# A change to a kernel

A Trainium2 kernel in raw Bass. Each change is traced through the code before it is run; then its result is given, and at the end why.

## The inputs

The reference program's inputs, by name, type and shape:

~~~text
x: float32 [64, 128, 256]
ctx_1024: float32 [64, 128, 256]
L0_attn_Wq: float32 [256, 1024]
L0_attn_bq: float32 [1024]
L0_attn_Wk: float32 [256, 1024]
L0_attn_Wv: float32 [256, 1024]
L0_attn_Wproj: float32 [1024, 256]
L0_attn_bproj: float32 [256]
L0_attn_Wr: float32 [256, 160]
L0_attn_br: float32 [160]
L0_attn_b_nd: float32 [10, 256]
L0_xattn_Wq: float32 [256, 256]
L0_xattn_Wk: float32 [256, 256]
L0_xattn_Wv: float32 [256, 256]
L0_xattn_Wo: float32 [256, 256]
L0_ffn_w_gate: float32 [8, 256]
L0_ffn_w_fc: float32 [8, 128, 256]
L0_ffn_w_proj: float32 [8, 256, 128]
~~~

## The kernel

This version passes the check below. Parts that the changes do not touch are left out, as marked.

~~~python
from contextlib import ExitStack
import concourse.bass as bass
from concourse import mybir
F32 = mybir.dt.float32
F32R = mybir.dt.float32r
U32 = mybir.dt.uint32
ALU = mybir.AluOpType
ACT = mybir.ActivationFunctionType
P = 128
BIG = 1.0e9
EPS = 1e-5
FILL = [
    ([("VX", 0, -1), ("Q", 1, 0)], [("K", 1, 0)]),
    ([("V", 1, 0)], [("WO", 0, -2)]),
    ([("Q", 2, 0)], [("K", 2, 0), ("LN2", 0, -2)]),
    ([("X2T", 0, -2), ("V", 2, 0)], [("Q", 3, 0)]),
    ([("K", 3, 0), ("RT", 0, -2)], [("V", 3, 0)]),
    ([("GATE", 0, -2)], [("XS", 0, 1), ("GT", 0, -2)]),
    ([("R", 0, 1), ("R", 1, 1)], [("C", 0, 1), ("C", 1, 1), ("R", 2, 1)]),
    ([("C", 2, 1), ("C", 3, 1), ("R", 3, 1)], [("C", 4, 1), ("C", 5, 1)]),
    ([("C", 6, 1), ("C", 7, 1)], [("X1C", 0, -1)]),
    ([("CS", 0, 0), ("WP", 0, 0)], []),
    ([("FC", 0, -2), ("FC", 1, -2)], [("FC", 2, -2), ("FC", 3, -2), ("LN1", 0, 0)]),
    ([("GB", 0, -2)], [("X1T", 0, 0), ("GB", 1, -2)]),
    ([("MO", 0, -2)], [("Q", 0, 1)]),
    ([("GB", 2, -2), ("MO", 1, -2)], [("K", 0, 1)]),
    ([("GB", 3, -2), ("MO", 2, -2)], [("V", 0, 1), ("MO", 3, -2)]),
    ([("QX", 0, 0)], [("LN3", 0, -2), ("KX", 0, 0)]),
]
SLOTS = len(FILL)
BANKED = {"Q": 4, "K": 4, "V": 4, "R": 4, "C": 8, "WP": 1, "X1T": 1, "QX": 1, "KX": 1, "VX": 1,
          "WO": 1, "X2T": 1, "RT": 1, "GT": 1, "FC": 4, "GB": 4}
BANK_ORDER = [it for a, b in FILL for it in a + b if it[0] in BANKED]
BANK = {(w, n): j % 2 for j, (w, n, _) in enumerate(BANK_ORDER)}
def decoder_kernel(nc, x, x_t, ctx_t, wq, bq, wk, wv, wproj, bproj, wr, br, b_rev,
                   xwq_t, xwk_t, xwv_t, xwo_t, wg_t, wfc_t, wpj_t, consts, out):
    B, T, E = x.shape
    NG = B // 2
    HD = wq.shape[1]
    H = 16
    DQ = HD // H
    NB = b_rev.shape[0]
    NE, I = wfc_t.shape[1], wfc_t.shape[2]
    XD = E // H
    KC = E // P
    N2 = 2 * T
    RW = 4 * NB
    R3 = 3 * RW
    ROW = 4 * T + T
    assert T == P and E == 2 * P and DQ == 64 and XD == 16 and I == P and NE == 8 and R3 <= P
    scratch = nc.dram_tensor("bias_scratch", [8, T * ROW], F32, kind="Internal").ap()
    with ExitStack() as es:
        def sb(name, cols, dt=F32, parts=P):
            return es.enter_context(nc.sbuf_tensor(name, [parts, cols], dt))
        def ps(name):
            return es.enter_context(nc.psum_tensor(name, [P, 512], F32))
        def sem(name):
            return es.enter_context(nc.semaphore(name))
        def pair(name, cols):
            return sb(name + "_hi", cols, F32R), sb(name + "_lo", cols, F32R)
# ... lines 61 to 65 left out
        wp_s = sb("wp_s", (HD // P) * E)
# ... lines 67 to 81 left out
        at = sb("at", 8 * N2)
# ... lines 83 to 90 left out
        xn = sb("xn", 2 * E)
# ... lines 92 to 96 left out
        x1 = sb("x1", 2 * E)
        x1_old = sb("x1_old", 2 * E)
        x1_t = pair("x1_t", KC * N2)
        qx = sb("qx", KC * N2)
        kx = [sb(f"kx{j}", KC * N2) for j in range(2)]
        vx = sb("vx", 2 * H * 2 * XD)
        ax = sb("ax", KC * N2)
        x2 = sb("x2", 2 * E)
        x2_t = pair("x2_t", KC * N2)
        logit = sb("logit", 2 * NE)
# ... lines 107 to 110 left out
        gate = sb("gate", 2 * NE)
        gate2 = sb("gate2", 2 * NE)
        g_t = (sb("g_t_hi", N2, F32R, NE), sb("g_t_lo", N2, F32R, NE))
        hg = pair("hg", 2 * N2)
        S = [ps("ps_s0"), ps("ps_s1")]
        TP = [ps("ps_t0"), ps("ps_t1")]
        AV = ps("ps_av")
        FB = [ps("ps_f0"), ps("ps_f1")]
        MOB = ps("ps_mo")
        pe = {w: sem(f"pe_{w}") for w in list(BANKED) + ["MO"]}
        ev = {w: sem(f"ev_{w}") for w in list(BANKED) + ["MO"]}
        scores = {h: sem(f"scores_{h}") for h in "AB"}
        masked = {h: sem(f"masked_{h}") for h in "AB"}
        exped = {h: sem(f"exped_{h}") for h in "AB"}
        inved = {h: sem(f"inved_{h}") for h in "AB"}
        normed = {h: sem(f"normed_{h}") for h in "AB"}
        turned = {h: sem(f"turned_{h}") for h in "AB"}
        prob_out = {h: sem(f"prob_out_{h}") for h in "AB"}
        summed = {h: sem(f"summed_{h}") for h in "AB"}
        av_out = {h: sem(f"av_out_{h}") for h in "AB"}
        x_split, x_split_lo = sem("x_split"), sem("x_split_lo")
        c_split, c_split_lo = sem("c_split"), sem("c_split_lo")
# ... lines 133 to 136 left out
        rstd_ready = [sem(f"rstd_ready{n}") for n in (1, 2, 3)]
        ln_done = [sem(f"ln_done{n}") for n in (1, 2, 3)]
        tops_ready, gexp_ready, gate_ready = sem("tops_ready"), sem("gexp_ready"), sem("gate_ready")
        gate_copied = sem("gate_copied")
        h_hi, h_lo = sem("h_hi"), sem("h_lo")
        ld_xt, ld_xn, ld_ct, st_out = sem("ld_xt"), sem("ld_xn"), sem("ld_ct"), sem("st_out")
        bias_w = [sem(f"bias_w{k}") for k in range(8)]
        bias_r = [sem(f"bias_r{k}") for k in range(8)]
# ... lines 145 to 153 left out
        eps_added = [sem(f"eps_added{n}") for n in (1, 2, 3)]
        def live(g):
            return not isinstance(g, int) or 0 <= g < NG
        def need(eng, s, value):
            if not isinstance(value, int) or value > 0:
                eng.wait_ge(s, value)
        def passed(eng, mark):
            eng.sem_inc(mark, 1)
        def heads_at(i, k):
            if k >= SLOTS:
                i, k = i + 1, k - SLOTS
            if k < 0:
                i, k = i - 1, k + SLOTS
            g = i if k < 8 else i - 1
            return ("A" if k < 8 else "B", g, k % 8) if live(g) else None
        def heads_before(i, k, d):
            k -= d
            while True:
                got = heads_at(i, k)
                if got or not isinstance(i, int):
                    return got
                k -= 8
                if 16 * i + k < 0:
                    return None
                while k < 0:
                    i, k = i - 1, k + SLOTS
        def rounds(eng, one_round):
            for i in (-1, 0, 1, 2):
                one_round(i)
            with eng.Fori(3, NG - 1) as i:
                one_round(i)
            for i in (NG - 1, NG, NG + 1):
                one_round(i)
        wq_d = wq.rearrange("(k p) n -> p k n", p=P)
        wk_d = wk.rearrange("(k p) n -> p k n", p=P)
        wv_d = wv.rearrange("(k p) n -> p k n", p=P)
        split_w = [
            (wq_d, wq_s, KC * HD, -1.0 / 8.0),
            (wk_d, wk_s, KC * HD, 1.0),
            (wv_d, wv_s, KC * HD, 1.0),
            (wr, wr_s, KC * 4 * R3, 1.0),
# ... lines 195 to 200 left out
        ]
        stages = [at[:, 0:2048], qkv[:, 0:2048]]
        NW = len(split_w)
        x_g = x.rearrange("(g s) t e -> g t s e", s=2)
        out_g = out.rearrange("(g s) t e -> g t s e", s=2)
        xt_g = x_t.rearrange("(k p) (g n) -> g p k n", p=P, n=N2)
        ct_g = ctx_t.rearrange("(k p) (g n) -> g p k n", p=P, n=N2)
        block = es.enter_context(nc.Block())
        @block.sync
        def _(sp):
            for n, (src, _, cols, _) in enumerate(split_w):
                if n >= 2:
                    sp.wait_ge(w_lo, n - 1)
                if src is wr:
                    for d in range(3):
                        for k in range(KC):
                            dst = stages[n % 2][:, k * 4 * R3:(k + 1) * 4 * R3].rearrange("p (b d n) -> p b d n", b=4, d=3)
                            sp.dma_start(dst[:, :, d, :], wr[k * P:(k + 1) * P, :].rearrange("p (b n) -> p b n", b=4)
                                         ).then_inc(ld_w[n % 2], 16)
                else:
                    dst = stages[n % 2][:, 0:cols]
                    if len(src.shape) == 3:
                        dst = dst.rearrange("p (k n) -> p k n", k=KC)
                    sp.dma_start(dst, src).then_inc(ld_w[n % 2], 16)
                if n == 0:
                    sp.dma_start(const[:, :], consts[:, :]).then_inc(ld_c[19], 16)
                    sp.dma_start(wp_s[:, :].rearrange("p (c n) -> p c n", n=E),
                                 wproj.rearrange("(c p) n -> p c n", p=P)).then_inc(ld_c[0], 16)
                    sp.dma_start(wo_s[:, :].rearrange("p (c n) -> p c n", n=E),
# ... lines 230 to 235 left out
                    for d in range(3):
                        for h in range(4):
                            sp.dma_start(c_s[0][d * RW + h * NB:d * RW + (h + 1) * NB, h * T:(h + 1) * T],
                                         b_rev[:, :]).then_inc(ld_c[7 + 4 * d + h], 16)
                    for k in range(8):
                        sp.dma_start(scratch[k, :].rearrange("(t w) -> t w", w=ROW)[:, 4 * T:ROW],
                                     c_s[1][:, 0:T]).then_inc(pad_w, 16)
            def one_round(i):
                for k in range(SLOTS):
                    if k == 0 and live(i):
                        need(sp, ev["WP"], i)
                        sp.dma_start(xn[:, :].rearrange("p (s e) -> p s e", s=2), x_g[i]).then_inc(ld_xn, 16)
                    if k == 0 and live(i + 1):
                        need(sp, c_split, i)
                        need(sp, c_split_lo, i)
                        sp.dma_start(raw[:, :].rearrange("p (k n) -> p k n", k=KC), xt_g[i + 1]).then_inc(ld_xt, 16)
                    if k == 6 and live(i):
                        need(sp, x_split, i + 2 if live(i + 1) else NG)
                        need(sp, x_split_lo, i + 2 if live(i + 1) else NG)
                        sp.dma_start(raw[:, :].rearrange("p (k n) -> p k n", k=KC), ct_g[i]).then_inc(ld_ct, 16)
                    for what, n, off in FILL[k][0] + FILL[k][1]:
                        if what == "C" and live(i + off):
                            need(sp, ev["C"], 8 * (i + off) + n + 1)
                            passed(sp, sp_passed)
                            need(sp, bias_r[n], 16 * (i + off))
                            if isinstance(i, int) and i + off == 0 and n == 0:
                                sp.wait_ge(pad_w, 128)
                            sp.dma_start(scratch[n, :].rearrange("(t w) -> t w", w=ROW)[:, 0:4 * T],
                                         c_s[n % 2][:, :]).then_inc(bias_w[n], 16)
                    g, m = (i, k + 4) if k < 4 else (i + 1, k - 12)
                    if (k < 4 or k >= 12) and live(g):
                        sp.wait_ge(bias_w[m], 16 * (g + 1))
                        passed(sp, sp_passed)
                        need(sp, masked["A"], 32 * g + 4 * (m - 4) + 4)
                        sp.dma_start(bias[m % 4][:, :],
                                     scratch[m, T - 1:T - 1 + T * (ROW - 1)].rearrange("(t w) -> t w", w=ROW - 1)[:, 0:4 * T]
                                     ).then_inc(bias_r[m], 16)
                    if k == 15 and live(i - 2):
                        need(sp, ln_done[2], i - 1)
                        sp.dma_start(out_g[i - 2], x2[:, :].rearrange("p (s e) -> p s e", s=2)).then_inc(st_out, 16)
            rounds(sp, one_round)
            sp.wait_ge(st_out, 16 * NG)
        @block.tensor
        def _(te):
            te.wait_ge(w_lo, NW)
            te.wait_ge(const_dve, 6)
            te.wait_ge(const_pool, 5)
            te.wait_ge(ld_c[19], 16)
            te.wait_ge(ld_c[0], 16)
            te.wait_ge(ld_c[1], 16)
            users = [None, None]
            def free_bank(i, what, n):
                b = BANK[(what, n)]
                if users[b] is not None:
                    w, m, g = users[b]
                    need(te, ev[w], BANKED[w] * g + m + 1)
                return FB[b]
            def three(out_ap, stationary, moving, first, last):
                nc.tensor.matmul(out_ap, stationary(0), moving(0), start=first, stop=False)
                nc.tensor.matmul(out_ap, stationary(0), moving(1), start=False, stop=False)
                return nc.tensor.matmul(out_ap, stationary(1), moving(0), start=False, stop=last)
            def k3(t, k, n):
                return t[:, k * n:(k + 1) * n]
            def item(i, what, n, off):
                g = i + off
                if not live(g):
                    return
                if what == "MO":
                    te.wait_ge(h_hi, 4 * g + n + 1)
                    te.wait_ge(h_lo, 4 * g + n + 1)
                    if n == 0:
                        need(te, ev["MO"], g)
                    for e in range(2):
                        for s in range(2):
                            for a, b in ((0, 0), (0, 1), (1, 0)):
                                last = nc.tensor.matmul(
                                    MOB[:, s * E:(s + 1) * E], hg[a][:, e * N2 + s * T:e * N2 + (s + 1) * T],
                                    k3(wpj_s[b], 2 * n + e, E), start=(n == 0 and e == 0 and s == 0 and a == 0 and b == 0),
                                    stop=(n == 3 and e == 1 and a == 1), skip_group_check=True)
                    last.then_inc(pe["MO"], 1)
                    return
                if what not in BANKED:
                    return
                F = free_bank(i, what, n)
                if what in "QK":
                    if n == 0:
                        te.wait_ge(x_split_lo, g + 1)
                    w = wq_s if what == "Q" else wk_s
                    for j in range(2):
                        c = 2 * n + j
                        for k in range(KC):
                            last = three(F[:, j * N2:(j + 1) * N2],
                                         lambda a: w[a][:, k * HD + c * P:k * HD + (c + 1) * P],
                                         lambda a: k3(xt[a], k, N2), k == 0, k == KC - 1)
                elif what == "V":
                    for s in range(2):
# ... lines 332 to 335 left out
                elif what == "R":
                    te.wait_ge(x_split_lo, g + 1)
                    for k in range(KC):
                        last = three(F[0:R3, 0:N2],
                                     lambda a: wr_s[a][:, (k * 4 + n) * R3:(k * 4 + n + 1) * R3],
                                     lambda a: k3(xt[a], k, N2), k == 0, k == KC - 1)
                elif what == "C":
                    hb, s = n // 2, n % 2
                    te.wait_ge(ev_rs, 4 * g + hb + 1)
                    last = nc.tensor.matmul(F[:, :], r_st[hb % 2][0:R3, s * T:(s + 1) * T], toep[0:R3, :],
                                            start=True, stop=True)
                elif what == "WP":
                    te.wait_ge(av_out["A"], 8 * g + 8)
                    for s in range(2):
                        for c in range(8):
                            last = nc.tensor.matmul(F[:, s * E:(s + 1) * E], at[:, c * N2 + s * T:c * N2 + (s + 1) * T],
                                                    k3(wp_s, c, E), start=c == 0, stop=c == 7)
                elif what in ("X1T", "X2T"):
                    src, done = (x1, ln_done[0]) if what == "X1T" else (x2, ln_done[1])
                    te.wait_ge(done, g + 1)
                    for k in range(KC):
                        for s in range(2):
                            last = nc.tensor.transpose(F[:, k * N2 + s * T:k * N2 + (s + 1) * T],
                                                       src[:, s * E + k * P:s * E + (k + 1) * P], ident[:, :])
                elif what in ("QX", "KX"):
                    if what == "QX":
                        te.wait_ge(ev["X1T"], g + 1)
                    else:
                        te.wait_ge(c_split_lo, g + 1)
                    w, mov = (xwq_s, x1_t) if what == "QX" else (xwk_s, ct)
                    for c in range(KC):
                        for k in range(KC):
                            last = three(F[:, c * N2:(c + 1) * N2],
                                         lambda a: w[a][:, k * E + c * P:k * E + (c + 1) * P],
                                         lambda a: k3(mov[a], k, N2), k == 0, k == KC - 1)
                elif what == "VX":
                    te.wait_ge(c_split_lo, g + 1)
                    for s in range(2):
                        for k in range(KC):
                            last = three(F[:, s * E:(s + 1) * E],
                                         lambda a: ct[a][:, k * N2 + s * T:k * N2 + (s + 1) * T],
                                         lambda a: k3(xwv_s[a], k, E), k == 0, k == KC - 1)
                elif what == "WO":
                    te.wait_ge(av_out["B"], 8 * g + 8)
                    for s in range(2):
                        for c in range(KC):
                            last = nc.tensor.matmul(F[:, s * E:(s + 1) * E], ax[:, c * N2 + s * T:c * N2 + (s + 1) * T],
                                                    k3(wo_s, c, E), start=c == 0, stop=c == KC - 1)
                elif what == "RT":
                    te.wait_ge(ev["X2T"], g + 1)
                    for s in range(2):
                        for k in range(KC):
# ... lines 388 to 394 left out
                elif what == "GB":
                    te.wait_ge(ev["GT"], g + 1)
                    for e in range(2):
                        nc.tensor.matmul(F[:, e * N2:(e + 1) * N2], one_r[:, 2 * n + e:2 * n + e + 1].to_broadcast([NE, P]), g_t[0][:, :], start=True, stop=False)
                        last = nc.tensor.matmul(F[:, e * N2:(e + 1) * N2], one_r[:, 2 * n + e:2 * n + e + 1].to_broadcast([NE, P]), g_t[1][:, :],
                                                start=False, stop=True)
                elif what == "FC":
                    for e in range(2):
                        for k in range(KC):
                            last = three(F[:, e * N2:(e + 1) * N2],
                                         lambda a: wfc_s[a][:, k * NE * I + (2 * n + e) * I:k * NE * I + (2 * n + e + 1) * I],
                                         lambda a: k3(x2_t[a], k, N2), k == 0, k == KC - 1)
                last.then_inc(pe[what], 1)
                users[BANK[(what, n)]] = (what, n, g)
            def score(i, k):
# ... lines 410 to 420 left out
                else:
                    te.wait_ge(ev["QX"], g + 1)
                    te.wait_ge(ev["KX"], g + 1)
                for h in range(4):
                    if kind == "A":
# ... lines 426 to 433 left out
            def turn(i, k):
                got = heads_at(i, k)
                if got is None:
                    return
                kind, g, m = got
                te.wait_ge(normed[kind], 8 * g + m + 1)
                back = heads_before(i, k, 2)
                if back:
                    need(te, prob_out[back[0]], 8 * back[1] + back[2] + 1)
                for h in range(4):
                    last = nc.tensor.transpose(TP[k % 2][:, h * T:(h + 1) * T], prob[k % 2][:, h * T:(h + 1) * T], ident[:, :])
                last.then_inc(turned[kind], 1)
            def weigh(i, k):
# ... lines 447 to 457 left out
                else:
                    te.wait_ge(ev["VX"], g + 1)
                for h in range(4):
                    rhs = prob_t[k % 2][:, h * T:(h + 1) * T]
# ... lines 462 to 471 left out
            def one_round(i):
                if not isinstance(i, int):
                    for what, n, off in BANK_ORDER[-2:]:
                        users[BANK[(what, n)]] = (what, n, i - 1 + off)
                for k in range(SLOTS):
                    score(i, k + 1)
                    for it in FILL[k][0]:
                        item(i, *it)
                    turn(i, k)
                    for it in FILL[k][1]:
                        item(i, *it)
                    weigh(i, k)
                if not isinstance(i, int):
                    for what, n, off in BANK_ORDER[-2:]:
                        users[BANK[(what, n)]] = (what, n, NG - 2 + off)
            rounds(te, one_round)
        @block.scalar
        def _(act):
            for n, (src, dst, cols, f) in enumerate(split_w):
                act.wait_ge(ld_w[n % 2], 16 * sum(3 * KC if split_w[j][0] is wr else 1 for j in range(n % 2, n + 1, 2)))
                nc.scalar.activation(dst[0][:, 0:cols], stages[n % 2][:, 0:cols], ACT.Copy, scale=f).then_inc(w_hi, 1)
            act.wait_ge(const_dve, 6)
# ... lines 494 to 497 left out
            def item(i, what, n, off):
# ... lines 499 to 501 left out
                F = FB[BANK[(what, n)]] if what in BANKED else None
                if what == "Q":
                    act.wait_ge(pe["Q"], 4 * g + n + 1)
                    need(act, scores["A"], 8 * g + 2 * (n - 2) + 2)
                    for j in range(2):
# ... lines 507 to 510 left out
                elif what == "K":
                    act.wait_ge(pe["K"], 4 * g + n + 1)
                    need(act, scores["A"], 8 * g + 2 * (n - 2) + 2)
                    for j in range(2):
# ... lines 515 to 517 left out
                elif what == "V":
                    act.wait_ge(pe["V"], 4 * g + n + 1)
                    need(act, summed["A"], 8 * g + 2 * (n - 2) + 2)
                    nc.scalar.activation(v_s[:, (n % 2) * 512:(n % 2 + 1) * 512], F[:, :], ACT.Copy).then_inc(ev["V"], 1)
                elif what == "R":
                    act.wait_ge(pe["R"], 4 * g + n + 1)
                    need(act, ev_rs, 4 * g + n)
                    nc.scalar.activation(r_f[0:R3, :], F[0:R3, 0:N2], ACT.Identity,
                                         bias=br_s[0:R3, n:n + 1]).then_inc(ev["R"], 1)
                elif what in ("X1T", "X2T"):
                    t, s, last = (x1_t, x1t_hi, pe["QX"]) if what == "X1T" else (x2_t, x2t_hi, pe["FC"])
                    act.wait_ge(pe[what], g + 1)
                    need(act, last, g if what == "X1T" else 4 * g)
                    nc.scalar.activation(t[0][:, :], F[:, :], ACT.Copy).then_inc(s, 1)
                elif what == "QX":
                    act.wait_ge(pe["QX"], g + 1)
                    need(act, scores["B"], 8 * g)
                    nc.scalar.activation(qx[:, :], F[:, :], ACT.Copy).then_inc(ev["QX"], 1)
                elif what == "GATE":
                    act.wait_ge(tops_ready, g + 1)
                    nc.scalar.activation(gsc[:, 2:4], gsc[:, 0:2], ACT.Exp).then_inc(gexp_ready, 1)
                elif what == "FC":
                    act.wait_ge(pe["FC"], 4 * g + n + 1)
                    need(act, pe["WP"], (i + 1) if live(i) else NG)
                    nc.scalar.activation(at[:, n * 512:(n + 1) * 512], F[:, :], ACT.Gelu).then_inc(ev["FC"], 1)
            def exps(i, k):
                got = heads_at(i, k)
                if got is None:
                    return
                kind, g, m = got
                p = prob[k % 2]
                for h in range(4):
                    act.wait_ge(masked[kind], 32 * g + 4 * m + h + 1)
                    nc.scalar.activation(p[:, h * T:(h + 1) * T], p[:, h * T:(h + 1) * T], ACT.Exp,
                                         bias=low[k % 2][:, h:h + 1], scale=-1.0,
                                         accum_out=total[k % 2][:, h:h + 1]).then_inc(exped[kind], 1)
            def av(i, k):
# ... lines 555 to 560 left out
                if kind == "A":
# ... lines 562 to 564 left out
                    dst = at[:, :].rearrange("p (c s t) -> p c s t", c=8, s=2)[:, 2 * hb:2 * hb + 2, s, :]
                    nc.scalar.activation(dst, AV[:, 0:2 * T].rearrange("p (c t) -> p c t", c=2), ACT.Copy).then_inc(av_out["A"], 1)
                else:
                    if m == 0:
                        need(act, pe["WO"], g)
                    r = 32 * hb
                    dst = ax[r:r + 32, :].rearrange("p (c s t) -> p c s t", c=2, s=2)[:, :, s, :]
                    nc.scalar.activation(dst, AV[r:r + 32, 0:2 * T].rearrange("p (c t) -> p c t", c=2), ACT.Copy).then_inc(av_out["B"], 1)
            def one_round(i):
                for k in range(SLOTS):
                    exps(i, k + 1)
                    for it in FILL[k][0] + FILL[k][1]:
                        item(i, *it)
                    av(i, k)
            rounds(act, one_round)
        @block.vector
        def _(dve):
# ... lines 582 to 601 left out
            dve.wait_ge(pad_w, 128)
            def norm_stats(F, res, g, which, n_sem):
                ch = ln_chain[which]
                nc.vector.tensor_tensor(y[:, :], F, res, ALU.add).then_inc(n_sem, 1)
                dve.wait_ge(n_sem, g + 1)
                for s in range(2):
                    nc.vector.bn_stats(stat[:, 6 * s:6 * s + 6], y[:, s * E:(s + 1) * E]).then_inc(ch, 1)
                dve.wait_ge(ch, 2 * g + 2)
                passed(dve, dve_passed)
                for s in range(2):
                    nc.vector.bn_aggr(mv[:, 2 * s:2 * s + 2], stat[:, 6 * s:6 * s + 6]).then_inc(stats_ready[which], 1)
            def norm_apply(dst, g, which):
                dve.wait_ge(rstd_ready[which], g + 1)
                for s in range(2):
                    last = nc.vector.tensor_scalar(dst[:, s * E:(s + 1) * E], y[:, s * E:(s + 1) * E],
                                                   mv[:, 2 * s:2 * s + 1], rstd[which][:, 2 + s:3 + s], ALU.subtract, ALU.mult)
                last.then_inc(ln_done[which], 1)
            def item(i, what, n, off):
                g = i + off
                if not live(g):
                    return
                F = FB[BANK[(what, n)]] if what in BANKED else None
                if what == "XS":
                    dve.wait_ge(ld_xt, 16 * (g + 1))
                    need(dve, pe["V"], 4 * g)
                    nc.vector.tensor_copy(xt[0][:, :], raw[:, :]).then_inc(x_split, 1)
                elif what == "CS":
                    dve.wait_ge(ld_ct, 16 * (g + 1))
                    need(dve, pe["VX"], g)
                    nc.vector.tensor_copy(ct[0][:, :], raw[:, :]).then_inc(c_split, 1)
                elif what == "R":
                    dve.wait_ge(ev["R"], 4 * g + n + 1)
                    need(dve, pe["C"], 8 * g + 2 * (n - 2) + 2)
                    r = r_st[n % 2][0:R3, :]
                    nc.vector.tensor_scalar(r, r_f[0:R3, :], pick[0:R3, 2:3], None, ALU.mult).then_inc(r_rounded, 1)
# ... lines 637 to 639 left out
                elif what == "C":
                    dve.wait_ge(pe["C"], 8 * g + n + 1)
                    if n >= 2:
                        dve.wait_ge(bias_w[n - 2], 16 * (g + 1))
                    else:
                        need(dve, bias_w[n + 6], 16 * g)
                    nc.vector.tensor_tensor(c_s[n % 2][:, :].rearrange("p (h t) -> p h t", h=4),
                                            F[:, :].rearrange("p (h t) -> p h t", h=4),
                                            cmask[:, :].unsqueeze(1).to_broadcast([P, 4, T]), ALU.add).then_inc(ev["C"], 1)
                elif what == "WP":
                    dve.wait_ge(pe["WP"], g + 1)
                    dve.wait_ge(xn_ready, g + 1)
                    need(dve, ln_done[1], g - 1)
                    need(dve, ev_rs, 4 * (i + 2 if live(i + 1) else NG))
                    norm_stats(F[:, :], xn[:, :], g, 0, ev["WP"])
                elif what == "LN1":
                    need(dve, x1_kept, g)
                    need(dve, pe["X1T"], g)
                    norm_apply(x1, g, 0)
                elif what in ("X1T", "X2T"):
                    t, s = (x1_t, x1t_hi) if what == "X1T" else (x2_t, x2t_hi)
                    dve.wait_ge(s, g + 1)
                    nc.vector.tensor_tensor(t[1][:, :], F[:, :], t[0][:, :].bitcast(F32), ALU.subtract).then_inc(ev[what], 1)
                elif what == "KX":
                    dve.wait_ge(pe["KX"], g + 1)
                    need(dve, scores["B"], 8 * g)
                    for j in range(2):
                        last = nc.vector.tensor_scalar(kx[j][:, :], F[:, :], pick[:, j:j + 1], None, ALU.mult)
                    last.then_inc(ev["KX"], 1)
                elif what == "VX":
                    dve.wait_ge(pe["VX"], g + 1)
                    need(dve, summed["B"], 8 * g)
                    for s in range(2):
                        dst = vx[:, s * 512:(s + 1) * 512].rearrange("p (h a d) -> p h a d", a=4, d=XD)[:, :, 0:4:3, :]
                        last = nc.vector.tensor_copy(dst, F[:, s * E:(s + 1) * E].rearrange("p (h a d) -> p h a d", a=2, d=XD))
                    last.then_inc(ev["VX"], 1)
                elif what == "WO":
                    dve.wait_ge(pe["WO"], g + 1)
                    dve.wait_ge(x1_kept, g + 1)
                    need(dve, ln_done[2], g)
                    norm_stats(F[:, :], x1_old[:, :], g, 1, ev["WO"])
                elif what == "LN2":
                    need(dve, st_out, 16 * g)
                    norm_apply(x2, g, 1)
                elif what == "RT":
                    dve.wait_ge(pe["RT"], g + 1)
                    nc.vector.tensor_copy(logit[:, :], F[:, 0:2 * NE]).then_inc(ev["RT"], 1)
                    dve.wait_ge(ev["RT"], g + 1)
                    passed(dve, dve_passed)
                    for s in range(2):
                        nc.vector.max(top[:, 8 * s:8 * s + 8], logit[:, NE * s:NE * s + NE]).then_inc(rt_chain, 1)
                    dve.wait_ge(rt_chain, 5 * g + 2)
# ... lines 692 to 698 left out
                    nc.vector.tensor_tensor(gsc[:, 0:2].unsqueeze(2), ranked[:, :, 1:2], ranked[:, :, 0:1],
                                            ALU.subtract).then_inc(tops_ready, 1)
                elif what == "GATE":
                    dve.wait_ge(gexp_ready, g + 1)
                    dve.wait_ge(rt_chain, 5 * g + 5)
# ... lines 704 to 709 left out
                    for s in range(2):
                        nc.vector.tensor_scalar(gate2[:, NE * s:NE * s + NE], iota8[:, :], topf[:, 8 * s + 1:8 * s + 2],
                                                gsc[:, 2 + s:3 + s], ALU.is_equal, ALU.mult).then_inc(ga_chain, 1)
                    need(dve, pe["GT"], g)
                    for s in range(2):
                        last = nc.vector.tensor_scalar(gate[:, NE * s:NE * s + NE], iota8[:, :], topf[:, 8 * s:8 * s + 1],
# ... lines 716 to 718 left out
                    nc.vector.tensor_tensor(gate[:, :], gate[:, :], gate2[:, :], ALU.add).then_inc(gate_ready, 1)
                elif what == "GT":
                    dve.wait_ge(pe["GT"], g + 1)
                    need(dve, pe["GB"], 4 * g)
                    nc.vector.tensor_copy(g_t[0][:, :], F[0:NE, 0:N2]).then_inc(gate_copied, 1)
                    dve.wait_ge(gate_copied, g + 1)
                    nc.vector.tensor_tensor(g_t[1][:, :], F[0:NE, 0:N2], g_t[0][:, :].bitcast(F32),
                                            ALU.subtract).then_inc(ev["GT"], 1)
                elif what == "GB":
                    dve.wait_ge(pe["GB"], 4 * g + n + 1)
                    dve.wait_ge(ev["FC"], 4 * g + n + 1)
                    h = at[:, n * 512:(n + 1) * 512]
                    nc.vector.tensor_tensor(h, h, F[:, :], ALU.mult).then_inc(ev["GB"], 1)
                    dve.wait_ge(ev["GB"], 4 * g + n + 1)
                    need(dve, pe["MO"], 4 * g + n)
                    nc.vector.tensor_copy(hg[0][:, :], h).then_inc(h_hi, 1)
                elif what == "LN3":
                    dve.wait_ge(pe["MO"], 4 * g + 4)
                    need(dve, ln_done[0], i + 1 if live(i) else NG)
                    norm_stats(MOB[:, :], x2[:, :], g, 2, ev["MO"])
                    norm_apply(x2, g, 2)
            def mask(i, k):
                got = heads_at(i, k)
                if got is None:
                    return
                kind, g, m = got
                dve.wait_ge(scores[kind], 8 * g + m + 1)
                if kind == "A":
                    dve.wait_ge(bias_r[m], 16 * (g + 1))
                back = heads_before(i, k, 2)
                if back:
                    need(dve, turned[back[0]], 8 * back[1] + back[2] + 1)
                passed(dve, dve_passed)
                for h in range(4):
                    add = bias[m % 4][:, h * T:(h + 1) * T] if kind == "A" else xmask[:, :]
                    nc.vector.tensor_tensor_reduce(prob[k % 2][:, h * T:(h + 1) * T], S[k % 2][:, h * T:(h + 1) * T], add,
                                                   1.0, 3.0e38, ALU.add, ALU.min,
                                                   low[k % 2][:, h:h + 1]).then_inc(masked[kind], 1)
            def invert(i, k):
                got = heads_at(i, k)
                if got is None:
                    return
                kind, g, m = got
                dve.wait_ge(exped[kind], 32 * g + 4 * m + 4)
                nc.vector.reciprocal(inv[k % 2][:, :], total[k % 2][:, :]).then_inc(inved[kind], 1)
            def prob_copy(i, k):
                got = heads_at(i, k)
                if got is None:
                    return
                kind, g, m = got
                dve.wait_ge(turned[kind], 8 * g + m + 1)
                back = heads_before(i, k, 2)
                if back:
                    need(dve, summed[back[0]], 8 * back[1] + back[2] + 1)
                nc.vector.tensor_copy(prob_t[k % 2][:, :], TP[k % 2][:, :]).then_inc(prob_out[kind], 1)
            def one_round(i):
                for k in range(SLOTS):
                    mask(i, k + 1)
                    for it in FILL[k][0]:
                        item(i, *it)
                    prob_copy(i, k)
                    invert(i, k + 1)
                    for it in FILL[k][1]:
                        item(i, *it)
            rounds(dve, one_round)
        @block.gpsimd
        def _(pool):
# ... lines 786 to 793 left out
            def root(g, which):
                pool.wait_ge(stats_ready[which], 2 * g + 2)
                passed(pool, pool_passed)
                r = rstd[which]
                nc.gpsimd.tensor_scalar(r[:, 0:2], mv[:, 1:4:2], EPS, 1.0, ALU.add, ALU.mult).then_inc(eps_added[which], 1)
                pool.wait_ge(eps_added[which], g + 1)
                nc.gpsimd.tensor_tensor(r[:, 2:4], r[:, 0:2], halfpow[:, :], ALU.pow).then_inc(rstd_ready[which], 1)
            def item(i, what, n, off):
                g = i + off
                if not live(g):
                    return
                if what == "XS":
                    pool.wait_ge(x_split, g + 1)
                    nc.gpsimd.tensor_tensor(xt[1][:, :], raw[:, :], xt[0][:, :].bitcast(F32), ALU.subtract).then_inc(x_split_lo, 1)
                elif what == "CS":
                    pool.wait_ge(c_split, g + 1)
                    nc.gpsimd.tensor_tensor(ct[1][:, :], raw[:, :], ct[0][:, :].bitcast(F32), ALU.subtract).then_inc(c_split_lo, 1)
                elif what == "WP":
                    root(g, 0)
                elif what == "WO":
                    root(g, 1)
                elif what == "LN3":
                    root(g, 2)
                elif what == "X1C":
                    pool.wait_ge(ln_done[0], g + 1)
                    need(pool, ev["WO"], g)
                    passed(pool, pool_passed)
                    nc.gpsimd.tensor_scalar(x1_old[:, :], x1[:, :], 1.0, 1.0, ALU.mult, ALU.mult).then_inc(x1_kept, 1)
                elif what == "GB":
                    pool.wait_ge(h_hi, 4 * g + n + 1)
                    nc.gpsimd.tensor_tensor(hg[1][:, :], at[:, n * 512:(n + 1) * 512], hg[0][:, :].bitcast(F32),
                                            ALU.subtract).then_inc(h_lo, 1)
            def normalise(i, k):
                got = heads_at(i, k)
                if got is None:
                    return
                kind, g, m = got
                pool.wait_ge(inved[kind], 8 * g + m + 1)
                p = prob[k % 2][:, :].rearrange("p (h t) -> p h t", h=4)
                nc.gpsimd.tensor_tensor(p, p, inv[k % 2][:, :].unsqueeze(2).to_broadcast([P, 4, T]), ALU.mult).then_inc(normed[kind], 1)
            def one_round(i):
                for k in range(SLOTS):
                    if k == 1 and live(i):
                        pool.wait_ge(ld_xn, 16 * (i + 1))
                        xs = xn[:, :].rearrange("p (s e) -> p s e", s=2)
                        nc.gpsimd.tensor_tensor(xs, xs, bproj_s[:, :].unsqueeze(1).to_broadcast([P, 2, E]), ALU.add).then_inc(xn_ready, 1)
                    for it in FILL[k][0]:
                        item(i, *it)
                    normalise(i, k + 1)
                    for it in FILL[k][1]:
                        item(i, *it)
            rounds(pool, one_round)
def kernel(**inputs):
# ... lines 847 to 850 left out
    B, T, E = a["x"].shape
    NE = a["L0_ffn_w_gate"].shape[0]
# ... lines 853 to 879 left out
    aps = {k: nc.dram_tensor(f"in_{k}", v.shape, mybir.dt.from_np(v.dtype), kind="ExternalInput").ap() for k, v in arrays.items()}
    out = nc.dram_tensor("out", (B, T, E), F32, kind="ExternalOutput").ap()
# ... lines 882 to 885 left out
~~~

## The check

Each version is built for the chip and then run in the instruction-level simulator with its race detector on. The run must end, and the outputs must be finite and agree with the reference within bounds. A version can fail by a data race, a semaphore race, a deadlock, NaN or inf, wrong values, a read of memory that it has not written, or a refusal by the build. The simulator fills memory that was never written with NaN and refuses most reads of bytes that still belong to an earlier tile.

## Change 1, to the kernel above

~~~diff
--- before.py
+++ after.py
@@ -10,25 +10,25 @@
 BIG = 1.0e9
 EPS = 1e-5
 FILL = [
-    ([("VX", 0, -1), ("Q", 1, 0)], [("K", 1, 0)]),
-    ([("V", 1, 0)], [("WO", 0, -2)]),
-    ([("Q", 2, 0)], [("K", 2, 0), ("LN2", 0, -2)]),
-    ([("X2T", 0, -2), ("V", 2, 0)], [("Q", 3, 0)]),
-    ([("K", 3, 0), ("RT", 0, -2)], [("V", 3, 0)]),
-    ([("GATE", 0, -2)], [("XS", 0, 1), ("GT", 0, -2)]),
-    ([("R", 0, 1), ("R", 1, 1)], [("C", 0, 1), ("C", 1, 1), ("R", 2, 1)]),
-    ([("C", 2, 1), ("C", 3, 1), ("R", 3, 1)], [("C", 4, 1), ("C", 5, 1)]),
-    ([("C", 6, 1), ("C", 7, 1)], [("X1C", 0, -1)]),
-    ([("CS", 0, 0), ("WP", 0, 0)], []),
-    ([("FC", 0, -2), ("FC", 1, -2)], [("FC", 2, -2), ("FC", 3, -2), ("LN1", 0, 0)]),
-    ([("GB", 0, -2)], [("X1T", 0, 0), ("GB", 1, -2)]),
-    ([("MO", 0, -2)], [("Q", 0, 1)]),
-    ([("GB", 2, -2), ("MO", 1, -2)], [("K", 0, 1)]),
-    ([("GB", 3, -2), ("MO", 2, -2)], [("V", 0, 1), ("MO", 3, -2)]),
-    ([("QX", 0, 0)], [("LN3", 0, -2), ("KX", 0, 0)]),
+    ([("K", 1, 0), ("LN3", 0, -3)], [("WO", 0, -2)]),
+    ([("Q", 2, 0), ("WON", 0, -2)], [("QX", 0, -1), ("LN2", 0, -2)]),
+    ([("K", 2, 0)], [("V", 2, 0), ("X2T", 0, -2)]),
+    ([("Q", 3, 0)], [("KX", 0, -1), ("RT", 0, -2)]),
+    ([("K", 3, 0)], [("V", 3, 0)]),
+    ([("XS", 0, 1), ("GATE", 0, -2)], [("VX", 0, -1)]),
+    ([("R", 0, 1), ("GT", 0, -2)], [("Q", 0, 1)]),
+    ([("R", 1, 1), ("C", 0, 1), ("X1C", 0, -1)], [("K", 0, 1), ("C", 1, 1)]),
+    ([("CS", 0, 0), ("C", 2, 1), ("WP", 0, 0)], [("R", 2, 1), ("C", 3, 1)]),
+    ([("R", 3, 1), ("C", 4, 1), ("WP", 1, 0)], [("C", 5, 1), ("WPN", 0, 0)]),
+    ([("FC", 0, -2), ("FC", 1, -2), ("LN1", 0, 0)], [("FC", 2, -2), ("FC", 3, -2)]),
+    ([("X1T", 0, 0), ("GB", 0, -2)], [("Q", 1, 1)]),
+    ([("GB", 1, -2), ("MO", 0, -2)], [("V", 0, 1), ("C", 6, 1)]),
+    ([("GB", 2, -2), ("MO", 1, -2)], [("V", 1, 1), ("C", 7, 1)]),
+    ([("GB", 3, -2)], [("MO", 2, -2)]),
+    ([], [("MO", 3, -2), ("MON", 0, -2)]),
 ]
 SLOTS = len(FILL)
-BANKED = {"Q": 4, "K": 4, "V": 4, "R": 4, "C": 8, "WP": 1, "X1T": 1, "QX": 1, "KX": 1, "VX": 1,
+BANKED = {"Q": 4, "K": 4, "V": 4, "R": 4, "C": 8, "X1T": 1, "QX": 1, "KX": 1, "VX": 1,
           "WO": 1, "X2T": 1, "RT": 1, "GT": 1, "FC": 4, "GB": 4}
 BANK_ORDER = [it for a, b in FILL for it in a + b if it[0] in BANKED]
 BANK = {(w, n): j % 2 for j, (w, n, _) in enumerate(BANK_ORDER)}
@@ -117,8 +117,8 @@
         AV = ps("ps_av")
         FB = [ps("ps_f0"), ps("ps_f1")]
         MOB = ps("ps_mo")
-        pe = {w: sem(f"pe_{w}") for w in list(BANKED) + ["MO"]}
-        ev = {w: sem(f"ev_{w}") for w in list(BANKED) + ["MO"]}
+        pe = {w: sem(f"pe_{w}") for w in list(BANKED) + ["WP", "MO"]}
+        ev = {w: sem(f"ev_{w}") for w in list(BANKED) + ["WP", "MO"]}
         scores = {h: sem(f"scores_{h}") for h in "AB"}
         masked = {h: sem(f"masked_{h}") for h in "AB"}
         exped = {h: sem(f"exped_{h}") for h in "AB"}
@@ -182,7 +182,7 @@
                 one_round(i)
             with eng.Fori(3, NG - 1) as i:
                 one_round(i)
-            for i in (NG - 1, NG, NG + 1):
+            for i in (NG - 1, NG, NG + 1, NG + 2):
                 one_round(i)
         wq_d = wq.rearrange("(k p) n -> p k n", p=P)
         wk_d = wk.rearrange("(k p) n -> p k n", p=P)
@@ -242,8 +242,8 @@
                                      c_s[1][:, 0:T]).then_inc(pad_w, 16)
             def one_round(i):
                 for k in range(SLOTS):
-                    if k == 0 and live(i):
-                        need(sp, ev["WP"], i)
+                    if k == 4 and live(i):
+                        need(sp, st_out, 16 * (i - 2))
                         sp.dma_start(xn[:, :].rearrange("p (s e) -> p s e", s=2), x_g[i]).then_inc(ld_xn, 16)
                     if k == 0 and live(i + 1):
                         need(sp, c_split, i)
@@ -270,9 +270,9 @@
                         sp.dma_start(bias[m % 4][:, :],
                                      scratch[m, T - 1:T - 1 + T * (ROW - 1)].rearrange("(t w) -> t w", w=ROW - 1)[:, 0:4 * T]
                                      ).then_inc(bias_r[m], 16)
-                    if k == 15 and live(i - 2):
-                        need(sp, ln_done[2], i - 1)
-                        sp.dma_start(out_g[i - 2], x2[:, :].rearrange("p (s e) -> p s e", s=2)).then_inc(st_out, 16)
+                    if k == 1 and live(i - 3):
+                        sp.wait_ge(ln_done[2], i - 2)
+                        sp.dma_start(out_g[i - 3], xn[:, :].rearrange("p (s e) -> p s e", s=2)).then_inc(st_out, 16)
             rounds(sp, one_round)
             sp.wait_ge(st_out, 16 * NG)
         @block.tensor
@@ -304,7 +304,7 @@
                     te.wait_ge(h_hi, 4 * g + n + 1)
                     te.wait_ge(h_lo, 4 * g + n + 1)
                     if n == 0:
-                        need(te, ev["MO"], g)
+                        te.wait_ge(ev["WP"], i + 1 if live(i) else NG)
                     for e in range(2):
                         for s in range(2):
                             for a, b in ((0, 0), (0, 1), (1, 0)):
@@ -313,6 +313,16 @@
                                     k3(wpj_s[b], 2 * n + e, E), start=(n == 0 and e == 0 and s == 0 and a == 0 and b == 0),
                                     stop=(n == 3 and e == 1 and a == 1), skip_group_check=True)
                     last.then_inc(pe["MO"], 1)
+                    return
+                if what == "WP":
+                    te.wait_ge(av_out["A"], 8 * g + 7 + n)
+                    if n == 0:
+                        need(te, ev["MO"], g - 2)
+                    for c in range(8):
+                        last = nc.tensor.matmul(MOB[:, n * E:(n + 1) * E], at[:, c * N2 + n * T:c * N2 + (n + 1) * T],
+                                                wp_s[:, c * E:(c + 1) * E], start=c == 0, stop=c == 7)
+                    if n == 1:
+                        last.then_inc(pe["WP"], 1)
                     return
                 if what not in BANKED:
                     return
@@ -344,12 +354,6 @@
                     te.wait_ge(ev_rs, 4 * g + hb + 1)
                     last = nc.tensor.matmul(F[:, :], r_st[hb % 2][0:R3, s * T:(s + 1) * T], toep[0:R3, :],
                                             start=True, stop=True)
-                elif what == "WP":
-                    te.wait_ge(av_out["A"], 8 * g + 8)
-                    for s in range(2):
-                        for c in range(8):
-                            last = nc.tensor.matmul(F[:, s * E:(s + 1) * E], at[:, c * N2 + s * T:c * N2 + (s + 1) * T],
-                                                    k3(wp_s, c, E), start=c == 0, stop=c == 7)
                 elif what in ("X1T", "X2T"):
                     src, done = (x1, ln_done[0]) if what == "X1T" else (x2, ln_done[1])
                     te.wait_ge(done, g + 1)
@@ -646,12 +650,12 @@
                     nc.vector.tensor_tensor(c_s[n % 2][:, :].rearrange("p (h t) -> p h t", h=4),
                                             F[:, :].rearrange("p (h t) -> p h t", h=4),
                                             cmask[:, :].unsqueeze(1).to_broadcast([P, 4, T]), ALU.add).then_inc(ev["C"], 1)
-                elif what == "WP":
+                elif what == "WPN":
                     dve.wait_ge(pe["WP"], g + 1)
                     dve.wait_ge(xn_ready, g + 1)
                     need(dve, ln_done[1], g - 1)
                     need(dve, ev_rs, 4 * (i + 2 if live(i + 1) else NG))
-                    norm_stats(F[:, :], xn[:, :], g, 0, ev["WP"])
+                    norm_stats(MOB[:, :], xn[:, :], g, 0, ev["WP"])
                 elif what == "LN1":
                     need(dve, x1_kept, g)
                     need(dve, pe["X1T"], g)
@@ -673,13 +677,13 @@
                         dst = vx[:, s * 512:(s + 1) * 512].rearrange("p (h a d) -> p h a d", a=4, d=XD)[:, :, 0:4:3, :]
                         last = nc.vector.tensor_copy(dst, F[:, s * E:(s + 1) * E].rearrange("p (h a d) -> p h a d", a=2, d=XD))
                     last.then_inc(ev["VX"], 1)
-                elif what == "WO":
+                elif what == "WON":
                     dve.wait_ge(pe["WO"], g + 1)
                     dve.wait_ge(x1_kept, g + 1)
                     need(dve, ln_done[2], g)
-                    norm_stats(F[:, :], x1_old[:, :], g, 1, ev["WO"])
+                    norm_stats(FB[BANK[("WO", 0)]][:, :], x1_old[:, :], g, 1, ev["WO"])
                 elif what == "LN2":
-                    need(dve, st_out, 16 * g)
+                    need(dve, ev["MO"], g)
                     norm_apply(x2, g, 1)
                 elif what == "RT":
                     dve.wait_ge(pe["RT"], g + 1)
@@ -732,11 +736,15 @@
                     dve.wait_ge(ev["GB"], 4 * g + n + 1)
                     need(dve, pe["MO"], 4 * g + n)
                     nc.vector.tensor_copy(hg[0][:, :], h).then_inc(h_hi, 1)
-                elif what == "LN3":
+                elif what == "MON":
                     dve.wait_ge(pe["MO"], 4 * g + 4)
                     need(dve, ln_done[0], i + 1 if live(i) else NG)
                     norm_stats(MOB[:, :], x2[:, :], g, 2, ev["MO"])
-                    norm_apply(x2, g, 2)
+                elif what == "LN3":
+                    dve.wait_ge(ev["WP"], i if live(i) else NG)
+                    if not live(i):
+                        dve.wait_ge(st_out, 16 * g)
+                    norm_apply(xn, g, 2)
             def mask(i, k):
                 got = heads_at(i, k)
                 if got is None:
@@ -808,11 +816,11 @@
                 elif what == "CS":
                     pool.wait_ge(c_split, g + 1)
                     nc.gpsimd.tensor_tensor(ct[1][:, :], raw[:, :], ct[0][:, :].bitcast(F32), ALU.subtract).then_inc(c_split_lo, 1)
-                elif what == "WP":
+                elif what == "WPN":
                     root(g, 0)
-                elif what == "WO":
+                elif what == "WON":
                     root(g, 1)
-                elif what == "LN3":
+                elif what == "MON":
                     root(g, 2)
                 elif what == "X1C":
                     pool.wait_ge(ln_done[0], g + 1)
@@ -833,7 +841,7 @@
                 nc.gpsimd.tensor_tensor(p, p, inv[k % 2][:, :].unsqueeze(2).to_broadcast([P, 4, T]), ALU.mult).then_inc(normed[kind], 1)
             def one_round(i):
                 for k in range(SLOTS):
-                    if k == 1 and live(i):
+                    if k == 5 and live(i):
                         pool.wait_ge(ld_xn, 16 * (i + 1))
                         xs = xn[:, :].rearrange("p (s e) -> p s e", s=2)
                         nc.gpsimd.tensor_tensor(xs, xs, bproj_s[:, :].unsqueeze(1).to_broadcast([P, 2, E]), ALU.add).then_inc(xn_ready, 1)
~~~

### Trace

1. The diff, in order.
- `FILL`: new placement. `LN3` moves to slot 0 with offset -3, QX/KX/VX to offset -1 (slots 1, 3, 5), Q1 and V1 to offset 1. `WON`, `WPN`, `MON` are new names for the norm statistics, and `WP` is split in two.
- `BANKED`: `WP` leaves the two F banks. The `pe`/`ev` semaphores for it stay.
- `rounds`: one more tail round, NG+2.
- sync: `xn` loads at k=4 after `st_out`; the output is stored from `xn` at k=1 for group i-3.
- tensor: `WP` writes `MOB`; `MO` n=0 waits `ev["WP"]`; the old WP branch is gone.
- vector: `WPN` reads `MOB`, `WON` reads the WO bank, `LN2` waits `ev["MO"]`, `MON` takes the statistics, `LN3` writes `xn`.
- gpsimd: `root` follows the new names; the bias add on `xn` moves to k=5.

2. Bank alternation. Items per round: Q, K, V, R 16, C 8, eight singles, FC 4, GB 4, which makes 40. That is even, so `j % 2` continues across rounds. In order: K1 0, WO 1, Q2 0, QX 1, K2 0, V2 1, X2T 0, Q3 1, KX 0, RT 1, K3 0, V3 1, VX 0, R0 1, GT 0, Q0 1, and so on to V1 1, C7 0, GB3 1. The last two are C7 (offset 1) and GB3 (offset -2), in different banks. At Fori entry the symbolic users are C7 of group i and GB3 of group i-3; at i=3 those are groups 3 and 0, which round 2 did issue. After the loop, NG-2+off gives NG-1 and NG-4, the real ones.

3. Name handling. Does `WP`, absent from `BANKED`, break a lookup? Tensor handles it before `if what not in BANKED: return`; vector and scalar take F only `if what in BANKED`; `WON` uses `FB[BANK[("WO", 0)]]` explicitly.

4. `MOB` shared by WP and MO. Round i: WP(i) at slots 8 and 9, WPN at 9, MO(i-2) at 12 to 15, MON at 15. WP n=0 waits `ev["MO"], g - 2`: at i=3 that is 1, and MON(0) in round 2 supplied it. MO n=0 waits `ev["WP"]` i+1, raised by the instruction in WPN that reads MOB. In round NG there is no WP, and `ev["WP"] >= NG` was met a round earlier, so can MO(NG-2) overwrite MOB while MON(NG-3) reads it? MO also waits `h_hi, 4 * g + 1`, raised by vector GB0 in slot 11, and vector had already executed `dve.wait_ge(n_sem, g + 1)` on its MOB read. Ordered.

5. Accumulation flags. WP n=1 starts with `start=c == 0` in the bank where n=0 lies. The Trainium skill's PSUM page says a first matmul clears the written-bits of the whole bank but not the data; n=0 has already stopped, so its sum stays. MO's single start clears the bits, and the s=1 half then overwrites.

6. WP's data. n=0 reads the s=0 columns of `at` after `8 * g + 7`, so heads m=0..6 are out; n=1 waits for 8. The split of m into hb and s in `av` is left out; the C item uses `n // 2, n % 2`, with which m=6 is the last s=0 head and m=7 writes only s=1 columns. Under that mapping the write of m=7 and the read of n=0 interleave but share no element.

7. `xn` lifetime, steady state. LN3(i-3) at slot 0 waits `ev["WP"] >= i`, so WPN(i-1) has read `xn`. The store at k=1 waits `ln_done[2] >= i-2`, which is group i-3. The load at k=4 waits `16 * (i - 2)`, which is stores 0..i-3. Gpsimd adds at slot 5, WPN reads at 9.

8. `xn` in rounds 1 and 2: the wait is -16 and 0, hence none. Can load 1 overwrite `xn` before WPN(0) read it? In round 0 at k=12 sync waits `ev["C"]` for C6 of group 1 (15). Vector issues that C6 at slot 12, after WPN at slot 9 waited out its own `n_sem`. So sync passes only after the read, and round 1 k=4 comes later. The same holds for round 2 with group 2. The gpsimd add precedes it through `xn_ready`.

9. Tail of `xn`. Rounds NG, NG+1, NG+2 handle groups NG-3, NG-2, NG-1. LN3 waits `ev["WP"] >= NG` and `st_out >= 16 * g`, the stores of all earlier groups, so `xn` is free. The last store happens in round NG+2 at k=1, and the final wait `16 * NG` is reachable.

10. `y` and `mv`. MON at slot 15 writes them, LN3 at slot 0 reads them, and WON at slot 1 waits `ln_done[2], g` with g=i-2, which is LN3(i-3). LN2 follows WON; WPN waits `ln_done[1], g - 1`; LN1 follows; MON waits `ln_done[0]`. WPN's `ev_rs` wait, 4(i+2), needs R3 of group i+1, which vector does first in slot 9. Lines 637 to 639, which finish R, are left out.

11. `x2`. LN2 of i-2 waits `ev["MO"] >= i-2`, so MON(i-3) has read it; X2T's reads precede MO on the tensor queue, whose completion MON awaited. The store no longer reads `x2`.

12. Cross attention moved a round. QX(i-1) slot 1, KX 3, VX 5; B heads of group i-1 start with `score(i, 8)` in slot 7 and `weigh` in slot 8. CS(i) in slot 8 waits `pe["VX"] >= i`, so `ct` is free. X1T(i)'s copy waits `pe["QX"] >= i`, met in slot 1. X1C(i-1) at slot 7 waits `ev["WO"] >= i-1`, met by WON in slot 1, and LN1 at slot 10 waits for the copy.

13. Q, K, V and XS. Score m=2 (slot 1) needs K1 from slot 0; m=4 (slot 3) needs Q2 at 1 and K2 at 2; m=6 (slot 5) needs Q3 and K3 at 3 and 4. V2 and V3 at 2 and 4 precede weigh 4 and 6. Q1 at slot 11 requires scores 8(i+1), issued by slot 6. XS at slot 5 waits `pe["V"], 4 * g`, met by V3 at slot 4.

14. Cycles. MO2 is now in the second list of slot 14, while vector's GB3 in the first list waits `pe["MO"] >= 4g+3`. Tensor first needs `turn(14)`, whose `normed` comes from gpsimd slot 13 and `inved` from vector slot 13. MO2 needs only `h_hi`/`h_lo` of GB2. No cycle. MON waits for MO3 behind `turn(15)`, which needs gpsimd slot 14. QX on tensor waits for `ev["WO"]` from WON in vector's first list of slot 1, ahead of `prob_copy`, and `turn(1)` precedes QX. C4 needs `ev_rs` of R2, produced in slot 8. The bias load m=0 at k=12 follows C0's store at k=7.

15. Weighing. No printed line leaves an unordered access, a wrong count or a cycle. The riskiest new access is the output going through `xn`, with no direct wait in rounds 1 and 2; sync's `need(sp, ev["C"], 8 * (i + off) + n + 1)` closes it. The left-out `av` mapping is a residual doubt. The forecast is a pass.

Verdict before the run: it passes the check (chance of passing: 83 in 100).

### Result

The version passed the check.

## Why change 1 passed

A near version failed with a data race:

~~~text
RaceCondition: Single-core race (core 0)
WRITE(xn) without proper synchronization with prior op READ(xn) that updates st_out to 480, but this WRITE only waited on st_out >= 464. The prior op is SDMA packets on HWDGE queue of SP (qSPDynamicHW) engines 0,1,2,3,4,5,6,7,8,9,10,11,12,13,14,15 (#680 on engine 0).
Prior Instruction I-524 :  SP DMACopy wait:S[ln_done3]>=30 out=[dt.float32@out_set+1900544:[[256, 128], [32768, 2], [1, 256]]] in=[dt.float32@xn_set:[[512, 128], [256, 2], [1, 256]]] queue=qSPDynamicHW mode=Copy oob_is_err=True cce_op=AluOpType.bypass single_packet=False ant_dge_precooked=True  update:S[st_out]+=16
[cut]
~~~

From that version to this one:

~~~diff
--- before.py
+++ after.py
@@ -743,4 +743,6 @@
                 elif what == "LN3":
                     dve.wait_ge(ev["WP"], i if live(i) else NG)
+                    if not live(i):
+                        dve.wait_ge(st_out, 16 * g)
                     norm_apply(xn, g, 2)
             def mask(i, k):
~~~

`xn` now carries both the residual input and the normalised output, so `norm_apply(xn, g, 2)` must not start until the previous group's output store has read `xn`.

In live rounds the order comes indirectly. `LN3` waits `ev["WP"] >= i`, which covers `WPN(i-1)`. `WPN(i-1)` waited for `xn_ready`, and so for load i-1, which sync issued after `st_out >= 16 * (i - 3)`. Those are stores 0 to i-4, exactly the ones before group i-3.

After the last load the chain no longer advances. In the message, `ln_done3>=30` and output offset 1900544 = 29 × 65536 identify the store of group 29, in round 32 by `i - 3`. The 464 = 16 × 29 equals the wait before load 31, the last if NG is 32 (inferred). The writer is not named; it is likely `LN3` for group 30 in round 33, which needs 480.

The near version differs only by lacking `if not live(i): dve.wait_ge(st_out, 16 * g)`. With it, group 30 waits for 16 × 30 = 480, and group 31 for 496.

The rule behind the message: a write must be ordered after the prior read, here by a wait for the count that the prior read raises, direct or through a chain of other waits. The Trainium skill's DMA page agrees that full completion counts order transfers.

On a chip. No chip run of this version is shown, and a pass in the simulator leaves that open.

The trace in hindsight. The forecast was right. Step 9 decided it: it takes rounds NG to NG+2 and cites `st_out >= 16 * g`, the wait missing from the near version. Step 7 gives the links for live rounds but never says that the load's wait is also what orders `LN3` behind the previous store. Step 15 puts the greatest risk in rounds 1 and 2; step 8's `ev["C"]` value of 15 recounts correctly. No step that bears on the result is false; step 1 counts `VX` among the items moved to offset -1, but `VX` had that offset before the change and only its slot moved, from 0 to 5. Step 6 rests on the left-out `av` mapping and step 10 on the unfinished R lines; the pass shows no fault there in the simulator.

To carry over. When a buffer takes on a second use and its store is ordered only through the next load's wait, follow the rounds after the last load, where that chain stops and a wait on the store, direct or through another chain, is needed.
